# Startup load order in the attention phase: later x batches, their layer-norm statistics, and the zero fill of the key stack

A Trainium2 kernel in raw Bass, reviewed for correctness before it was run.

## The reference

~~~python
import numpy as np
import jax
import jax.numpy as jnp
def _softmax(x, axis=-1):
    return jax.nn.softmax(x, axis=axis)
def _gelu(x):
    return jax.nn.gelu(x, approximate=True)
def _silu(x):
    return jax.nn.silu(x)
def _sigmoid(x):
    return jax.nn.sigmoid(x)
def _layernorm(x, axis=-1, eps=1e-05):
    m = jnp.mean(x, axis=axis, keepdims=True)
    v = jnp.var(x, axis=axis, keepdims=True)
    return (x - m) / jnp.sqrt(v + eps)
def _scatter_add(tgt, idx, src, axis=0):
    return tgt.at[idx].add(src)
def _segment_sum(src, seg, n):
    return jax.ops.segment_sum(src, seg, n)
kernel_name = 'mk_xattn_ffn_d1_seqx_r4_258176'
def setup_inputs(seed: int=0):
    np.random.seed(seed)
    _w = jnp.asarray
    def _rec_inputs():
        import jax
        import jax.numpy as jnp
        _rk = jax.random.key(seed)
        x = -1.394e-06 + 0.9999 * jax.random.normal(jax.random.fold_in(_rk, 1), (32, 100, 256), jnp.float32)
        _lenS = 100 - jax.random.randint(jax.random.fold_in(_rk, 7), (32,), 0, max(1, 100 // 4) + 1, jnp.int32)
        _lenS2 = 361 - jax.random.randint(jax.random.fold_in(_rk, 8), (32,), 0, max(1, 361 // 4) + 1, jnp.int32)
        _ctx_1024P = jax.random.normal(jax.random.fold_in(_rk, 11), (32, 16, 256), jnp.float32)
        _ctx_1024c = jax.random.dirichlet(jax.random.fold_in(_rk, 511), 0.3 * jnp.ones((16,), jnp.float32), (32, 361))
        _ctx_1024t = jnp.einsum('bsk,bkd->bsd', _ctx_1024c, _ctx_1024P)
        _ctx_1024t = _ctx_1024t * jax.lax.rsqrt(jnp.mean(jnp.square(_ctx_1024t)) + 1e-12) * 0.953939
        ctx_1024 = -0.000292821 + 1.00034 * (_ctx_1024t + 0.3 * jax.random.normal(jax.random.fold_in(_rk, 611), (32, 361, 256), jnp.float32))
        return (x, ctx_1024)
    x, ctx_1024 = _rec_inputs()
    def _L0_xattn_setup():
        import jax, jax.numpy as jnp
        import numpy as np
        NUM_HEADS = 16
        D_MODEL = 256
        LN_EPS = 1e-05
        key = jax.random.key(seed)
        ks = jax.random.split(key, 10)
        B, S, D = (2, 512, D_MODEL)
        s = 1.0 / np.sqrt(D)
        return {'encoded': jax.random.normal(ks[0], (B, S, D), jnp.float32), 'decoded': jax.random.normal(ks[1], (B, S, D), jnp.float32), 'Wq': jax.random.normal(ks[2], (D, D), jnp.float32) * s, 'bq': jax.random.normal(ks[3], (D,), jnp.float32) * s, 'Wk': jax.random.normal(ks[4], (D, D), jnp.float32) * s, 'bk': jax.random.normal(ks[5], (D,), jnp.float32) * s, 'Wv': jax.random.normal(ks[6], (D, D), jnp.float32) * s, 'bv': jax.random.normal(ks[7], (D,), jnp.float32) * s, 'gamma': jnp.ones((D,), jnp.float32), 'beta': jnp.zeros((D,), jnp.float32)}
    _L0_xattn_all = _L0_xattn_setup()
    _L0_xattn_in = {k: v for k, v in _L0_xattn_all.items() if k in ('Wq', 'bq', 'Wk', 'bk', 'Wv', 'bv', 'gamma', 'beta')}
    del _L0_xattn_all
    def _L0_ffn_setup():
        import jax, jax.numpy as jnp
        import numpy as np
        E = 8
        TOP_K = 2
        LN_EPS = 1e-05
        def _layernorm(x, g, b):
            mu = jnp.mean(x, axis=-1, keepdims=True)
            var = jnp.var(x, axis=-1, keepdims=True)
            return (x - mu) * jax.lax.rsqrt(var + LN_EPS) * g + b
        key = jax.random.key(seed)
        ks = jax.random.split(key, 4)
        B, T, H, HF = (4, 512, 256, 512)
        s_in = 1.0 / np.sqrt(H)
        s_hid = 1.0 / np.sqrt(HF)
        return {'x': jax.random.normal(ks[0], (B, T, H), dtype=jnp.float32), 'ln_g': jnp.ones((H,), dtype=jnp.float32), 'ln_b': jnp.zeros((H,), dtype=jnp.float32), 'rW': jax.random.normal(ks[1], (H, E), dtype=jnp.float32) * s_in, 'rb': jnp.zeros((E,), dtype=jnp.float32), 'W1': jax.random.normal(ks[2], (E, H, HF), dtype=jnp.float32) * s_in, 'b1': jnp.zeros((E, HF), dtype=jnp.float32), 'W2': jax.random.normal(ks[3], (E, HF, H), dtype=jnp.float32) * s_hid, 'b2': jnp.zeros((E, H), dtype=jnp.float32)}
    _L0_ffn_all = _L0_ffn_setup()
    _L0_ffn_in = {k: v for k, v in _L0_ffn_all.items() if k in ('ln_g', 'ln_b', 'rW', 'rb', 'W1', 'b1', 'W2', 'b2')}
    del _L0_ffn_all
    return {'x': x, 'ctx_1024': ctx_1024, 'L0_xattn_Wq': _L0_xattn_in['Wq'], 'L0_xattn_bq': _L0_xattn_in['bq'], 'L0_xattn_Wk': _L0_xattn_in['Wk'], 'L0_xattn_bk': _L0_xattn_in['bk'], 'L0_xattn_Wv': _L0_xattn_in['Wv'], 'L0_xattn_bv': _L0_xattn_in['bv'], 'L0_xattn_gamma': _L0_xattn_in['gamma'], 'L0_xattn_beta': _L0_xattn_in['beta'], 'L0_ffn_ln_g': _L0_ffn_in['ln_g'], 'L0_ffn_ln_b': _L0_ffn_in['ln_b'], 'L0_ffn_rW': _L0_ffn_in['rW'], 'L0_ffn_rb': _L0_ffn_in['rb'], 'L0_ffn_W1': _L0_ffn_in['W1'], 'L0_ffn_b1': _L0_ffn_in['b1'], 'L0_ffn_W2': _L0_ffn_in['W2'], 'L0_ffn_b2': _L0_ffn_in['b2']}
def reference(x, ctx_1024, L0_xattn_Wq, L0_xattn_bq, L0_xattn_Wk, L0_xattn_bk, L0_xattn_Wv, L0_xattn_bv, L0_xattn_gamma, L0_xattn_beta, L0_ffn_ln_g, L0_ffn_ln_b, L0_ffn_rW, L0_ffn_rb, L0_ffn_W1, L0_ffn_b1, L0_ffn_W2, L0_ffn_b2):
    import jax
    import jax.numpy as jnp
    def _L0_xattn_ref(encoded, decoded, Wq, bq, Wk, bk, Wv, bv, gamma, beta):
        import jax, jax.numpy as jnp
        import numpy as np
        NUM_HEADS = 16
        D_MODEL = 256
        LN_EPS = 1e-05
        B, Sq, D = decoded.shape
        H = NUM_HEADS
        dh = D // H
        q = decoded @ Wq.T + bq
        k = encoded @ Wk.T + bk
        v = encoded @ Wv.T + bv
        q = q.reshape(B, Sq, H, dh).transpose(0, 2, 1, 3)
        k = k.reshape(B, -1, H, dh).transpose(0, 2, 1, 3)
        v = v.reshape(B, -1, H, dh).transpose(0, 2, 1, 3)
        qk = jnp.einsum('bhqd,bhkd->bhqk', q, k)
        qk = jnp.where(jnp.isnan(qk), -jnp.inf, qk)
        attn = jax.nn.softmax(qk, axis=-1)
        attn = jnp.where(jnp.isnan(attn), 0.0, attn)
        v = jnp.where(jnp.isnan(v), 0.0, v)
        z = jnp.einsum('bhqk,bhkd->bhqd', attn, v)
        z = z.reshape(B, Sq, D)
        x = z + decoded
        mu = jnp.mean(x, axis=-1, keepdims=True)
        var = jnp.var(x, axis=-1, keepdims=True)
        return (x - mu) * jax.lax.rsqrt(var + LN_EPS) * gamma + beta
    def _L0_ffn_ref(x, ln_g, ln_b, rW, rb, W1, b1, W2, b2):
        import jax, jax.numpy as jnp
        import numpy as np
        E = 8
        TOP_K = 2
        LN_EPS = 1e-05
        def _layernorm(x, g, b):
            mu = jnp.mean(x, axis=-1, keepdims=True)
            var = jnp.var(x, axis=-1, keepdims=True)
            return (x - mu) * jax.lax.rsqrt(var + LN_EPS) * g + b
        z = _layernorm(x, ln_g, ln_b)
        logits = jnp.einsum('bth,he->bte', z, rW) + rb
        probs = jax.nn.softmax(logits, axis=-1)
        topv, topi = jax.lax.top_k(probs, TOP_K)
        mask = jnp.sum(jax.nn.one_hot(topi, E, dtype=probs.dtype) * topv[..., None], axis=-2)
        denom = jnp.maximum(jnp.sum(mask, axis=-1, keepdims=True), 1e-08)
        w = mask / denom
        hid = jax.nn.gelu(jnp.einsum('bth,ehf->btef', z, W1) + b1, approximate=False)
        outs = jnp.einsum('btef,efh->bteh', hid, W2) + b2
        mixed = jnp.sum(outs * w[..., None], axis=2)
        return x + mixed
    x = x + _L0_xattn_ref(ctx_1024, _layernorm(x, axis=-1), L0_xattn_Wq, L0_xattn_bq, L0_xattn_Wk, L0_xattn_bk, L0_xattn_Wv, L0_xattn_bv, L0_xattn_gamma, L0_xattn_beta)
    x = x + _L0_ffn_ref(_layernorm(x, axis=-1), L0_ffn_ln_g, L0_ffn_ln_b, L0_ffn_rW, L0_ffn_rb, L0_ffn_W1, L0_ffn_b1, L0_ffn_W2, L0_ffn_b2)
    return x
_drawn_inputs = setup_inputs
def setup_inputs(seed=0):
    import zlib
    import numpy as np
    out = dict(_drawn_inputs(seed))
    spreads = {'L0_xattn_gamma': (1.0, 0.2),
     'L0_xattn_beta': (0.0, 0.1),
     'L0_ffn_ln_g': (1.0, 0.2),
     'L0_ffn_ln_b': (0.0, 0.1),
     'L0_ffn_rb': (0.0, 0.1),
     'L0_ffn_b1': (0.0, 0.461),
     'L0_ffn_b2': (0.0, 0.312)}
    factors = {'L0_xattn_bk': 8.0}
    for name, (base, spread) in spreads.items():
        noise = np.random.default_rng([zlib.crc32(name.encode()), seed]).standard_normal(out[name].shape)
        drawn = base * np.exp(spread * noise) if base else spread * noise
        out[name] = jnp.asarray(drawn.astype(out[name].dtype))
    for name, factor in factors.items():
        out[name] = (out[name] * factor).astype(out[name].dtype)
    return out
~~~

## The kernel before

This version passed the check below.

Parts that the change does not touch are left out, as marked.

~~~python
import concourse.bass as bass
from concourse import mybir
from contextlib import ExitStack
FP32 = mybir.dt.float32
BF16 = mybir.dt.bfloat16
I32 = mybir.dt.int32
U32 = mybir.dt.uint32
ALU = mybir.AluOpType
ACT = mybir.ActivationFunctionType
AXIS = mybir.AxisListType
B, Q, D = 32, 100, 256
KEYS = 361
H, DH = 16, 16
E, HF = 8, 512
EPS = 1e-5
KT = 3
KPAD = KT * 128
LAST = KEYS - 2 * 128
PROD = [0, 0, 0, 1, 1, 2]
QPART = [0, 1, 2, 0, 1, 0]
ROWS = 16 * len(PROD)
MROW = 125
QPAD = 128
G = 4
NG = G * KT
TINY = 1e-30
FIRST = 4
X_LOADS = [slice(0, FIRST), slice(FIRST, 12), slice(12, 22), slice(22, B)]
X_PER = {-1: 10, 0: 5, 1: 5}
X_PARTS = [slice(0, FIRST), slice(FIRST, 12), slice(12, B)]
SCORES_LAG, GUARD_LAG, VALUES_LAG = 4, 5, 7
NT = (2 * B * Q + E * 127) // 128
ROW = D + 2
CH = 16
class Batch:
    def __init__(self, turn, c):
        self.index = turn * 3 + c if c or isinstance(turn, int) else turn * 3
        self.slot = c % 3
        self.turn = turn + c // 3 if c // 3 else turn
        self.known = isinstance(turn, int)
    def valid(self):
        return not self.known or 0 <= self.index < B
class Tile:
    def __init__(self, turn, c):
        self.known = isinstance(turn, int)
        self.base, self.c = turn, c
        self.index = turn * 4 + c if c or self.known else turn * 4
        self.slot = c % 2
        self.ring = c % 4
        self.pair = turn * 2 + c // 2 if c // 2 or self.known else turn * 2
        self.turn = turn + c // 4 if c // 4 else turn
    def later(self, n):
        return Tile(self.base, self.c + n)
def after(eng, sem, value):
    if isinstance(value, int) and value <= 0:
        return
    eng.wait_ge(sem, value)
def lagging(turn, i, s, lag):
    return Batch(turn, i + (s - lag) // NG), (s - lag) % NG
def pipeline(eng, iteration, first=1, last=9):
    for i in range(-3, 3 * first):
        iteration(0, i)
    with eng.Fori(first, last) as turn:
        for r in range(3):
            iteration(turn, r)
    for i in range(3 * last, 35):
        iteration(0, i)
def build(nc, x, ctx_t, wq_t, bq, wk_t, bk, wv_t, bv, gamma, beta, ln_g, ln_b, rw, rb, w1, b1, w2, b2,
          ident_d, route_c, sum_c, zscr, zf_d, odd_d, out):
    es = ExitStack()
    with es:
        def sem(name):
            return es.enter_context(nc.semaphore(name))
        def sb(stack, name, shape, dt=FP32):
            return stack.enter_context(nc.sbuf_tensor(name, shape, dt))
        def pb(stack, name, shape, dt=FP32):
            return stack.enter_context(nc.psum_tensor(name, shape, dt))
        x_all = sb(es, "x_all", [Q, B, D])
        logits = sb(es, "logits", [Q, B, E])
        rw_s = sb(es, "rw_s", [128, 2, E])
        rb_s = sb(es, "rb_s", [Q, E])
        w1_s = sb(es, "w1_s", [128, 2, E, HF])
        ident = sb(es, "ident", [128, 128])
        mean0 = sb(es, "mean0", [Q, B])
        rstd0 = sb(es, "rstd0", [Q, B])
        x_loaded = [sem(f"x_loaded{k}") for k in range(4)]
        k_const, q_const, v_const, tail_const = sem("k_const"), sem("q_const"), sem("v_const"), sem("tail_const")
        ones_loaded = sem("ones_loaded")
        stacks_zeroed = sem("stacks_zeroed")
        w1_loaded = sem("w1_loaded")
        x2_step = sem("x2_step")
        zeros_written = sem("zeros_written")
        memsets, pad_written, ones_written = sem("memsets"), sem("pad_written"), sem("ones_written")
        ln0_step = sem("ln0_step")
        stats0_done = sem("stats0_done")
        x2_stored = sem("x2_stored")
        wt = sb(es, "wt", [Q, 2, B])
        att = ExitStack()
        with att:
            stats0 = sb(att, "stats0", [Q, B, 6])
            ln0 = [sb(att, f"ln0_{k}", [Q, B]) for k in range(4)]
            ct = sb(att, "ct", [128, 3, 2, KPAD])
            wq_s = sb(att, "wq_s", [128, 2, D])
            wk_s = sb(att, "wk_s", [128, 2, D])
            wv_s = sb(att, "wv_s", [128, 2, D])
            bq_s = sb(att, "bq_s", [128, 2])
            bk_s = sb(att, "bk_s", [128, 2])
            bv_s = sb(att, "bv_s", [128, D])
            row_c = [sb(att, f"row_c{k}", [Q, D]) for k in range(4)]
            drow = sb(att, "drow", [Q, D])
            dt_s = sb(att, "dt_s", [128, 2, Q])
            q_part = sb(att, "q_part", [128, 3, 3, 2, QPAD], BF16)
            q_rest = sb(att, "q_rest", [128, 2, Q])
            k_part = sb(att, "k_part", [128, 3, 3, 2, KEYS], BF16)
            zero_rows = sb(att, "zero_rows", [MROW - ROWS, 8 * QPAD], BF16)
            ones_row = sb(att, "ones_row", [128 - MROW, KEYS], BF16)
            k_rest = sb(att, "k_rest", [128, 2, KEYS])
            k_stack = sb(att, "k_stack", [128, 3, H, KEYS], BF16)
            q_stack = sb(att, "q_stack", [128, 3, H, QPAD], BF16)
            v_raw = sb(att, "v_raw", [128, KT * H, DH])
            v_neg = sb(att, "v_neg", [128, KT * H, DH])
# ... lines 122 to 162 left out
            k_rest_ready, low_ready = sem("k_rest_ready"), sem("low_ready")
            v_biased, v_neg_ready, v_ready = sem("v_biased"), sem("v_neg_ready"), sem("v_ready")
            s_row_done, max_done = sem("s_row_done"), sem("max_done")
            mt_done, m_step = sem("mt_done"), sem("m_step")
            s_t_done, exp_done, p_ready, pv_done = sem("s_t_done"), sem("exp_done"), sem("p_ready"), sem("pv_done")
            zt_copied, zrow_done, z_step, tail_step = sem("zt_copied"), sem("zrow_done"), sem("z_step"), sem("tail_step")
            zf_stored = [sem(f"zf_stored{k}") for k in range(3)]
            norm_ready, rstd_ready, pool_step, zf_ready = sem("norm_ready"), sem("rstd_ready"), sem("pool_step"), sem("zf_ready")
            norm_ready_y, u_normalised, norm_ready_t = sem("norm_ready_y"), sem("u_normalised"), sem("norm_ready_t")
            POOL_STEPS = 3
            u_ready, nb_ready = sem("u_ready"), sem("nb_ready")
            rstd0_ready, nb0_ready, td_ready, xbeta_ready = sem("rstd0_ready"), sem("nb0_ready"), sem("td_ready"), sem("xbeta_ready")
            zft_done, zft_copied, logits_done, logits_ready = sem("zft_done"), sem("zft_copied"), sem("logits_done"), sem("logits_ready")
            M_STEPS = 2
            m_high_ready, m_mid_ready = sem("m_high_ready"), sem("m_mid_ready")
            ROW_SLOTS, h = [], 0
            for n in ROW_COUNTS:
                ROW_SLOTS.append(tuple(range(h, h + n)))
                h += n
            STACK_LOADS = 16 * len(PROD)
            Z_STEPS = 3
            blk = att.enter_context(nc.Block())
            @blk.sync
            def _(sp):
                sp.dma_start(wk_s[:], wk_t).then_inc(k_const, 16)
                sp.wait_ge(pad_written, 1)
                sp.dma_start(ct[:, 0, :, 0:KEYS], ctx_t[0]).then_inc(ctx_loaded[0], 16)
                sp.dma_start(bk_s[:], bk).then_inc(k_const, 16)
                sp.dma_start(ct[:, 1, :, 0:KEYS], ctx_t[1]).then_inc(ctx_loaded[1], 16)
                sp.dma_start(wv_s[:], wv_t).then_inc(v_const, 16)
                sp.dma_start(bv_s[:], bv.unsqueeze(0).broadcast_to([128, D])).then_inc(v_const, 16)
                sp.wait_ge(zeros_written, 1)
                sp.dma_start(k_stack[ROWS:MROW].rearrange("r s h k -> r (s h k)").rearrange("r (a n) -> r a n", n=2 * KEYS),
                             zero_rows[:, 0:2 * KEYS].unsqueeze(1).broadcast_to([MROW - ROWS, 3 * H // 2, 2 * KEYS])).then_inc(stacks_zeroed, 16)
                sp.dma_start(q_stack[ROWS:MROW].rearrange("r s h k -> r (s h k)").rearrange("r (a n) -> r a n", n=8 * QPAD),
                             zero_rows[:, 0:8 * QPAD].unsqueeze(1).broadcast_to([MROW - ROWS, 3 * H // 8, 8 * QPAD])).then_inc(stacks_zeroed, 16)
                sp.dma_start(ct[:, 2, :, 0:KEYS], ctx_t[2]).then_inc(ctx_loaded[2], 16)
                sp.wait_ge(pad_written, 2)
                def later_loads():
                    sp.wait_ge(ones_written, 1)
                    sp.dma_start(k_stack[MROW:128].rearrange("r s h k -> r (s h) k"),
                                 ones_row[:].unsqueeze(1).broadcast_to([128 - MROW, 3 * H, KEYS])).then_inc(ones_loaded, 16)
                    for dst, src in zip(row_c, (gamma, beta, ln_g, ln_b)):
                        sp.dma_start(dst[:], src.unsqueeze(0).broadcast_to([Q, D])).then_inc(tail_const, 16)
                    sp.dma_start(rw_s[:], rw.rearrange("(c p) e -> p c e", p=128)).then_inc(tail_const, 16)
                    sp.dma_start(rb_s[:], rb.unsqueeze(0).broadcast_to([Q, E])).then_inc(tail_const, 16)
                def iteration(turn, i):
                    n, w, m, d, f = (Batch(turn, i + k) for k in (4, 2, 1, -1, -3))
                    if f.valid():
                        sp.wait_ge(zf_ready, f.index + 1)
                        sp.dma_start(zf_d[f.index, :, 0:D], zf_s[:, f.slot]).then_inc(zf_stored[f.slot], 16)
                        sp.wait_ge(x2_step, f.index + 1)
                        sp.dma_start(out[f.index], x_all[:, f.index]).then_inc(x2_stored, 16)
                    if n.known and i == -1:
                        later_loads()
                    def load_ctx():
                        after(sp, v_done, 2 * (n.index - 2))
                        sp.dma_start(ct[:, n.slot, :, 0:KEYS], ctx_t[n.index]).then_inc(ctx_loaded[n.slot], 16)
                    if n.valid() and not (n.known and n.index <= 3):
                        load_ctx()
                    if w.valid():
                        sp.wait_ge(low_ready, 2 * w.index + 1)
                        after(sp, s_t_done, NG * w.index - NG * 2)
                        for g, s in enumerate(PROD):
                            sp.dma_start(k_stack[g:ROWS:len(PROD), w.slot].rearrange("r h k -> r (h k)"),
                                         k_part[:, w.slot, s].rearrange("p t k -> p (t k)")).then_inc(k_stacked[w.slot], 16)
                        sp.wait_ge(low_ready, 2 * w.index + 2)
                        for g, s in enumerate(QPART):
                            sp.dma_start(q_stack[g:ROWS:len(PROD), w.slot].rearrange("r h k -> r (h k)"),
                                         q_part[:, w.slot, s].rearrange("p t k -> p (t k)")).then_inc(q_stacked[w.slot], 16)
                    if n.known and n.index == 3:
                        load_ctx()
# ... lines 235 to 237 left out
                    if m.valid():
                        sp.wait_ge(m_step, M_STEPS * m.index + M_STEPS)
                        for s in range(3):
                            sp.dma_start(q_stack[MROW + s:MROW + s + 1, m.slot, :, 0:Q], m_part[:, s]).then_inc(m_stacked[m.slot], 16)
                    if d.valid():
                        sp.wait_ge(z_stored[d.slot], 16 * d.turn + 16)
# ... lines 244 to 252 left out
            def _(pool):
                nc.gpsimd.memset(zero_rows[:], 0.0).then_inc(zeros_written, 1)
                for n, (dst, fill) in enumerate(((half[:], -0.5), (v_aug[:, :, :, DH:32], 0.0), (v_aug[:, :, :, DH:DH + 1], 1.0))):
                    nc.gpsimd.memset(dst, fill).then_inc(memsets, 1)
                    pool.wait_ge(memsets, n + 1)
                g = nc.gpsimd
                def inverse_deviation_x(k):
                    pool.wait_ge(ln0_step, 8 * (k + 1))
                    g.tensor_tensor(rstd0[:, X_PARTS[k]], ln0[0][:, X_PARTS[k]], half[:].broadcast_to([Q, X_PARTS[k].stop - X_PARTS[k].start]), ALU.pow).then_inc(rstd0_ready, 1)
                inverse_deviation_x(0)
                def iteration(turn, i):
                    a, b, e = (Batch(turn, i + k) for k in (3, 1, -2))
                    if a.known and i == 2:
                        for k in range(4):
                            pool.wait_ge(x_loaded[k], 16)
                        pool.wait_ge(tail_const, 16 * 6)
                    def inverse_deviation(k):
# ... lines 270 to 277 left out
                    if e.valid():
                        inverse_deviation(0)
                        g.tensor_tensor(xbeta[:], x_all[:, e.index, :], row_c[1][:], ALU.add).then_inc(xbeta_ready, 1)
                    if e.valid():
                        pool.wait_ge(norm_ready_y, e.index + 1)
# ... lines 283 to 295 left out
                    if e.valid():
                        inverse_deviation(2)
                        g.tensor_tensor(x_all[:, e.index, :], y[:], u[:], ALU.add).then_inc(x2_step, 1)
                        pool.wait_ge(norm_ready_t, e.index + 1)
                        g.tensor_tensor(t1[:], t1[:], row_c[2][:], ALU.mult).then_inc(pool_step, 1)
# ... lines 301 to 311 left out
            def _(pe):
                def project(b, item):
                    def earlier(n):
                        return min(b.index + n, B) if b.known else b.index + n
                    if item < 4:
# ... lines 317 to 321 left out
                        if c == 0:
# ... lines 323 to 326 left out
                            else:
                                after(pe, q_rest_ready, 2 * b.index)
                        last = nc.tensor.matmul(pj[1 - t][:, 0:KEYS], wk_s[:, c, t * 128:t * 128 + 128],
                                                ct[:, b.slot, c, 0:KEYS], start=(c == 0), stop=(c == 1))
                        if c == 1:
                            last.then_inc(k_done, 1)
# ... lines 333 to 337 left out
                        for c in range(2):
                            last = nc.tensor.transpose(pj[0][:, c * Q:c * Q + Q], drow[:, c * 128:c * 128 + 128], ident[0:Q, 0:Q])
                        last.then_inc(dt_done, 1)
                    elif item < 7:
                        t = item - 5
                        if t == 0:
                            pe.wait_ge(dt_copied, b.index + 1)
                        for c in range(2):
                            last = nc.tensor.matmul(pj[0][:, t * Q:t * Q + Q], wq_s[:, c, t * 128:t * 128 + 128],
                                                    dt_s[:, c, :], start=(c == 0), stop=(c == 1))
                        if t == 1:
                            last.then_inc(q_done, 1)
                    else:
                        kt = item - 7
                        if b.known and b.index == 0:
                            pe.wait_ge(v_const, 32)
                        if kt == 0:
                            pe.wait_ge(k_rest_ready, 2 * earlier(2) - 1)
                        elif kt == 2:
                            pe.wait_ge(q_rest_ready, 2 * earlier(2))
                        bank = pj[1 - kt // 2]
                        for c in range(2):
                            last = nc.tensor.matmul(bank[:, kt % 2 * D:kt % 2 * D + D], ct[:, b.slot, c, kt * 128:kt * 128 + 128],
                                                    wv_s[:, c, :], start=(c == 0), stop=(c == 1))
                        if kt > 0:
                            last.then_inc(v_done, 1)
                def score_rows(b, h):
                    if h == 0:
                        pe.wait_ge(q_stacked[b.slot], STACK_LOADS * b.turn + STACK_LOADS)
                        pe.wait_ge(k_stacked[b.slot], STACK_LOADS * b.turn + STACK_LOADS)
                    if h == 0 and b.known and b.index == 0:
                        pe.wait_ge(stacks_zeroed, 32)
                    after(pe, max_done, H * b.index + h - 1)
                    nc.tensor.matmul(s_row[h % 2][:, 0:KEYS], q_stack[0:MROW, b.slot, h, :],
                                     k_stack[0:MROW, b.slot, h, 0:KEYS], start=True, stop=True).then_inc(s_row_done, 1)
                def max_transposed(b, d):
                    pe.wait_ge(max_done, H * b.index + H)
                    if d.valid():
                        pe.wait_ge(z_step, Z_STEPS * (d.index + 1))
                    else:
                        after(pe, m_step, M_STEPS * b.index)
                    nc.tensor.transpose(tr[0:H, 0:Q], negmax[:], ident[0:Q, 0:Q]).then_inc(mt_done, 1)
                def scores(b, g):
                    if g == 0:
                        if b.known and b.index == 0:
                            pe.wait_ge(ones_loaded, 16)
                        pe.wait_ge(m_stacked[b.slot], 48 * b.turn + 48)
                    after(pe, exp_done, NG * b.index + g - 1)
                    kt = g % KT
                    n = LAST if kt == KT - 1 else 128
                    for j in range(4):
                        h = 4 * (g // KT) + j
                        last = nc.tensor.matmul(s_t[g % 2][0:n, j * Q:j * Q + Q], k_stack[:, b.slot, h, kt * 128:kt * 128 + n],
                                                q_stack[:, b.slot, h, 0:Q], start=True, stop=True)
                    last.then_inc(s_t_done, 1)
                def values(b, g):
                    if g == 0:
                        pe.wait_ge(v_ready, b.index + 1)
                        after(pe, zt_copied, b.index)
                    pe.wait_ge(p_ready, NG * b.index + g + 1)
                    kt, grp = g % KT, g // KT
                    n = LAST if kt == KT - 1 else 128
                    for j in range(4):
                        last = nc.tensor.matmul(zt[32 * j:32 * j + 32, grp * Q:grp * Q + Q], v_aug[0:n, b.slot, kt * H + 4 * grp + j, :],
                                                p_t[0:n, g % 4, j * Q:j * Q + Q], start=(kt == 0), stop=(kt == KT - 1))
# ... lines 403 to 457 left out
            def _(act):
                def copy_parts(a, item):
# ... lines 460 to 467 left out
                            nc.scalar.activation(q_part[:, a.slot, 0, t, 0:Q], pj[0][:, t * Q:t * Q + Q], ACT.Identity,
                                                 bias=bq_s[:, t:t + 1]).then_inc(qh_ready, 1)
                    elif item < 4:
                        t = item - 2
                        act.wait_ge(k_done, 2 * a.index + 1 + t)
                        if t == 0:
                            after(act, k_stacked[a.slot], STACK_LOADS * a.turn)
                        nc.scalar.activation(k_part[:, a.slot, 0, t, :], pj[1 - t][:, 0:KEYS], ACT.Identity,
                                             bias=bk_s[:, t:t + 1]).then_inc(kh_ready, 1)
                    elif item == 4:
                        act.wait_ge(q_rest_ready, 2 * a.index + 2)
                        nc.scalar.activation(q_part[:, a.slot, 1, :, 0:Q], q_rest[:], ACT.Copy).then_inc(qm_ready, 1)
                    elif item == 5:
                        act.wait_ge(k_rest_ready, 2 * a.index + 2)
                        nc.scalar.activation(k_part[:, a.slot, 1], k_rest[:], ACT.Copy).then_inc(km_ready, 1)
                def normalised(b, dst, ready):
                    nc.scalar.activation(dst[:], x_all[:, b.index, :], ACT.Identity, bias=nb0[:, bass.ds(b.index, 1)],
                                         scale=rstd0[:, bass.ds(b.index, 1)]).then_inc(ready, 1)
                def apply_norm(b, nth):
                    act.wait_ge(nb_ready, 3 * b.index + nth + 1)
                    dst, src, ready = ((y, u, norm_ready_y), (u, y, u_normalised), (t1, u, norm_ready_t))[nth]
                    nc.scalar.activation(dst[:], src[:], ACT.Identity, bias=nb[:], scale=rstd[:]).then_inc(ready, 1)
                def exponentials(b, g):
                    act.wait_ge(s_t_done, NG * b.index + g + 1)
                    after(act, pv_done, NG * b.index + g - 3)
                    n = LAST if g % KT == KT - 1 else 128
                    nc.scalar.activation(p_t[0:n, g % 4, :], s_t[g % 2][0:n, 0:4 * Q], ACT.Exp).then_inc(exp_done, 1)
                xv = x.rearrange("b q d -> q b d")
                act.dma_start(x_all[:, X_LOADS[0], :], xv[:, X_LOADS[0], :]).then_inc(x_loaded[0], 16)
                act.dma_start(ident[:], ident_d).then_inc(q_const, 16)
                act.dma_start(wq_s[:], wq_t).then_inc(q_const, 16)
                act.dma_start(bq_s[:], bq).then_inc(q_const, 16)
                for k in range(1, 4):
                    act.dma_start(x_all[:, X_LOADS[k], :], xv[:, X_LOADS[k], :]).then_inc(x_loaded[k], 16)
                act.wait_ge(k_const, 32)
                def iteration(turn, i):
                    a, b, d, e, f = (Batch(turn, i + k) for k in (3, 1, -1, -2, -3))
                    if a.known and i == -3:
                        act.wait_ge(q_const, 48)
                    if a.known and i in (1, 2):
                        act.wait_ge(nb0_ready, i + 1)
                    for s in range(NG):
                        if a.valid() and s == (5 if a.known and a.index == 0 else X_SLOTS[0]):
                            if a.known and a.index == 0:
                                act.wait_ge(nb0_ready, 1)
                            normalised(a, drow, d_ready)
                        n, g = lagging(turn, i, s, SCORES_LAG)
                        if n.valid():
                            exponentials(n, g)
                        if d.valid() and s == Z_SLOTS[0]:
                            act.wait_ge(pv_done, NG * d.index + NG)
                            after(act, zrow_done, d.index)
                            nc.scalar.activation(zt_s[:], zt[:, 0:G * Q], ACT.Copy).then_inc(zt_copied, 1)
                        if f.valid() and s == F_SLOTS[1]:
                            act.wait_ge(zft_done, f.index + 1)
                            nc.scalar.activation(zft[:], tr[:, 0:2 * Q], ACT.Copy).then_inc(zft_copied, 1)
                        if a.valid():
                            for item in ACT_ITEMS.get(s, ()):
                                copy_parts(a, item)
                        if d.valid() and s == X_SLOTS[1]:
                            normalised(d, td, td_ready)
                        if e.valid() and s in NORM_SLOTS:
                            apply_norm(e, NORM_SLOTS.index(s))
                        if b.valid() and s == MAX_STEPS[0]:
                            act.wait_ge(mt_done, b.index + 1)
                            p = Batch(turn, i)
                            if p.valid():
                                act.wait_ge(m_stacked[p.slot], 48 * p.turn + 48)
                            nc.scalar.activation(m_part[:, 0], tr[0:H, 0:Q], ACT.Copy).then_inc(m_high_ready, 1)
                        if b.valid() and s == MAX_STEPS[2]:
                            act.wait_ge(m_step, M_STEPS * b.index + 1)
                            nc.scalar.activation(m_part[:, 1], m_rest[:], ACT.Copy).then_inc(m_mid_ready, 1)
                pipeline(act, iteration)
            @blk.vector
            def _(dve):
                v = nc.vector
                v.memset(ct[:, :, :, KEYS:KPAD], 0.0).then_inc(pad_written, 1)
                v.memset(ones_row[:], 1.0).then_inc(ones_written, 1)
                v.memset(q_part[:, :, :, :, Q:QPAD].rearrange("p a s t k -> p (a s t) k"), 0.0).then_inc(pad_written, 1)
# ... lines 547 to 551 left out
                def x_sums(batches):
                    for b in batches:
                        v.bn_stats(stats0[:, b, :], x_all[:, b, :]).then_inc(stats0_done, 1)
                def x_variance(k):
                    part = X_PARTS[k]
# ... lines 557 to 567 left out
                def x_offset(k):
                    part = X_PARTS[k]
                    dve.wait_ge(rstd0_ready, k + 1)
                    v.scalar_tensor_tensor(nb0[:, part], mean0[:, part], -1.0, rstd0[:, part], ALU.mult, ALU.mult).then_inc(nb0_ready, 1)
                dve.wait_ge(x_loaded[0], 16)
                x_sums(range(B)[X_LOADS[0]])
                def projections(a, item):
                    if item == 1:
# ... lines 576 to 580 left out
                    elif item < 4:
                        t = item - 2
                        dve.wait_ge(kh_ready, 2 * a.index + 1 + t)
                        after(dve, low_ready, 2 * a.index - 1)
                        v.scalar_tensor_tensor(k_rest[:, t], pj[1 - t][:, 0:KEYS], bk_s[:, t:t + 1], k_part[:, a.slot, 0, t, :],
                                               ALU.add, ALU.subtract).then_inc(k_rest_ready, 1)
                    elif item == 4:
                        dve.wait_ge(v_done, 2 * a.index + 1)
                        bias2 = bv_s[:, :].unsqueeze(1).broadcast_to([128, 2, D])
                        v.tensor_tensor(v_raw[:, 0:2 * H, :].rearrange("p (t h) d -> p t (h d)", t=2), pj[1][:, :].rearrange("p (t n) -> p t n", t=2),
                                        bias2, ALU.add).then_inc(v_biased, 1)
# ... lines 592 to 600 left out
                def row_max(b, h):
                    dve.wait_ge(s_row_done, H * b.index + h + 1)
                    if h == 0:
                        after(dve, mt_done, b.index)
                    v.tensor_reduce(negmax[:, h:h + 1], s_row[h % 2][0:Q, 0:KEYS], AXIS.X, ALU.max, negate=True).then_inc(max_done, 1)
                def max_rest(b):
                    dve.wait_ge(m_high_ready, b.index + 1)
# ... lines 608 to 622 left out
                def z_normalised(b):
                    dve.wait_ge(z_step, Z_STEPS * b.index + 2)
                    p = Batch(b.turn, b.slot - 1) if not b.known else Batch(0, b.index - 1)
                    if p.valid():
                        dve.wait_ge(z_stored[p.slot], 16 * p.turn + 16)
                    v.tensor_tensor(zn[:], heads[:, :, 0:DH], rden[:].unsqueeze(2).broadcast_to([Q, H, DH]),
                                    ALU.mult).then_inc(z_step, 1)
                def statistics(b, nth):
# ... lines 631 to 645 left out
                TAIL = 6
# ... lines 647 to 649 left out
                def iteration(turn, i):
                    a, b, d, e, f = (Batch(turn, i + k) for k in (3, 1, -1, -2, -3))
                    for s in range(NG):
# ... lines 653 to 665 left out
                        if a.known and i == -3 and s == 5:
                            x_offset(0)
                        if a.known and i in (-1, 0, 1) and s < X_PER[i]:
                            b0 = 12 + sum(X_PER[j] for j in range(-1, i)) + s
                            for k in (2, 3):
                                if b0 == X_LOADS[k].start:
                                    dve.wait_ge(x_loaded[k], 16)
                            x_sums(range(b0, b0 + 1))
                        r = b if DVE_ITEMS.get(s, 0) >= 4 else a
# ... lines 675 to 697 left out
                    if a.known and i == -3:
                        dve.wait_ge(x_loaded[1], 16)
                        x_sums(range(B)[X_LOADS[1]])
                        x_variance(1)
                    if a.known and i == -2:
# ... lines 703 to 708 left out
        with ffn:
# ... lines 710 to 765 left out
            def _(sp):
# ... lines 767 to 770 left out
                sp.dma_start(b1_s[:], b1).then_inc(w2_loaded, 16)
                sp.dma_start(b2_s[:], b2.unsqueeze(0).broadcast_to([128, E, D])).then_inc(w2_loaded, 16)
                sp.wait_ge(zeros_ready, 1)
                sp.dma_start(odd_d.rearrange("b q d -> (b q d)").rearrange("(p r n) -> p r n", p=128, n=640),
                             zeros[:].unsqueeze(1).broadcast_to([128, B * Q * D // (128 * 640), 640])).then_inc(odd_zeroed, 16)
                sp.wait_ge(gates_ready, 2)
                sp.dma_start(zf_d[:, :, D:ROW].rearrange("b q c -> q b c"), wq2[:]).then_inc(gates_stored, 16)
# ... lines 778 to 867 left out
            def _(pool):
                for m in range(2 * B // CH):
                    pool.wait_ge(tile_hot_ready, m + 1)
                    number = lanes[:, m * CH:m * CH + CH].unsqueeze(2).broadcast_to([Q, CH, NT])
                    nc.gpsimd.tensor_tensor(picked[:, m % 2, :, 0, :], tile_hot[:, m % 2], number, ALU.mult).then_inc(number_ready, 1)
                gathers = [pool.alloc_register(f"gathers{k}") for k in range(2)]
# ... lines 874 to 907 left out
            def _(dve):
# ... lines 909 to 914 left out
                def over_e(t):
                    return t.unsqueeze(2).broadcast_to([Q, B, E])
                v.memset(zeros[:], 0.0).then_inc(zeros_ready, 1)
                revb = rev.unsqueeze(1).broadcast_to([Q, B, E])
                step(v.tensor_reduce(col[0][:], logits[:], AXIS.X, ALU.max))
                step(v.tensor_tensor(big[1][:], logits[:], over_e(col[0][:]), ALU.subtract))
# ... lines 921 to 950 left out
                count = cum[at][:, 15 + B, :]
                step(v.tensor_tensor(over[:], count.unsqueeze(2).broadcast_to([Q, E, B]), steps.unsqueeze(1).broadcast_to([Q, E, B]), ALU.is_gt))
                step(v.tensor_reduce(ends[0][:, 4:], over[:], AXIS.X, ALU.add))
                en = 0
# ... lines 955 to 957 left out
                step(v.tensor_scalar(first[:], ends[en][:, 3:3 + E], 128.0, None, ALU.mult))
                step(v.tensor_tensor(past[:], lanes[:, 0:NT].unsqueeze(2).broadcast_to([Q, NT, E]),
                                     ends[en][:, 4:].unsqueeze(1).broadcast_to([Q, NT, E]), ALU.is_ge))
                step(v.tensor_reduce(te[:], past[:], AXIS.X, ALU.add))
                step(v.tensor_scalar(te_i[:], te[:], float(E - 1), None, ALU.min))
                step(v.tensor_tensor(big[1][:], cum[at][:, 15:15 + B, :], first[:].unsqueeze(1).broadcast_to([Q, B, E]), ALU.add))
                step(v.tensor_tensor(big[1][:].rearrange("q b e -> q (b e)"), p_r[0:Q, 0:B * E], big[1][:].rearrange("q b e -> q (b e)"), ALU.add))
                for c in range(2):
# ... lines 966 to 972 left out
                for m in range(2 * B // CH):
                    c, b0, h = m * CH // B, m * CH % B, m % 2
                    def part(t, w):
                        return t[:, c, b0:b0 + CH].unsqueeze(2).broadcast_to([Q, CH, w])
                    if m >= 2:
                        dve.wait_ge(picked_done, m - 1)
                    v.tensor_tensor(tile_hot[:, h], lanes[:, 0:NT].unsqueeze(1).broadcast_to([Q, CH, NT]), part(tile_of, NT), ALU.is_equal).then_inc(tile_hot_ready, 1)
                    v.tensor_tensor(lane_hot[:, h], lanes.unsqueeze(1).broadcast_to([Q, CH, 128]), part(lane, 128), ALU.is_equal).then_inc(lane_hot_ready, 1)
                dve.wait_ge(picked_done, 2 * B // CH)
                step(v.tensor_copy(idx_t[0][:], p_y[0][:, 0:NT]))
# ... lines 983 to 1033 left out
TAIL_SLOTS = (2, 6, 9)
NORM_SLOTS = (4, 8, 11)
MAX_SLOT = 10
MAX_STEPS = (10, 10, 10, 11)
Z_SLOTS = (6, 8, 9)
F_SLOTS = (3, 4, 5, 6)
X_SLOTS = (0, 8)
PROJECTIONS = {0: (7,), 1: (8,), 2: (9,), 3: (0, 1), 4: (2, 3), 6: (4,), 7: (5,), 8: (6,)}
ACT_ITEMS = {3: (2,), 4: (3,), 6: (0, 5), 8: (1,), 10: (4,)}
DVE_ITEMS = {2: 4, 3: 5, 4: 2, 5: 3, 6: 6, 9: 1}
ROW_COUNTS = (0, 2, 2, 2, 2, 2, 2, 2, 2, 0, 0, 0)
def kernel(**inputs):
# ... lines 1046 to 1053 left out
    arrays = {
        "x": p["x"],
        "ctx_t": np.ascontiguousarray(ctx.transpose(0, 2, 1).reshape(B, 2, 128, KEYS).transpose(0, 2, 1, 3)),
        "wq_t": lay(p["xattn_Wq"][order]), "bq": p["xattn_bq"][order].reshape(2, 128).T,
        "wk_t": lay(p["xattn_Wk"][order]), "bk": p["xattn_bk"][order].reshape(2, 128).T,
# ... lines 1059 to 1063 left out
        "route_c": np.concatenate([np.tile(np.concatenate([np.arange(E, 0, -1), 128 * np.arange(B), np.arange(128)]), (Q, 1)),
# ... lines 1065 to 1068 left out
    args = {k: nc.dram_tensor("in_" + k, a.shape, mybir.dt.from_np(a.dtype), kind="ExternalInput").ap() for k, a in arrays.items()}
    args["zscr"] = nc.dram_tensor("zscr", [3, H, Q, DH], FP32, kind="Internal").ap()
    args["zf_d"] = nc.dram_tensor("zf_d", [B, Q, ROW], FP32, kind="Internal").ap()
    args["odd_d"] = nc.dram_tensor("odd_d", [B, Q, D], FP32, kind="Internal").ap()
    args["out"] = nc.dram_tensor("out_x", [B, Q, D], FP32, kind="ExternalOutput").ap()
# ... lines 1074 to 1077 left out
~~~

## The change

The change shortens the path to the first batch's scores by taking work off the DMA queues and the vector engine that batch 0 does not need. The zero fill of `k_stack` is split. Slot 0 is cleared at the start, and slots 1 and 2 are cleared in `later_loads` under their own semaphore, which the tensor engine awaits before batch 1. The x loads for batches 12 to 31 are issued by the scalar engine at iteration -1 instead of at the start, and their `bn_stats` move to iterations 0 and 1, ten each.

~~~diff
--- before.py
+++ after.py
@@ -25,9 +25,9 @@
 NG = G * KT
 TINY = 1e-30
 FIRST = 4
 X_LOADS = [slice(0, FIRST), slice(FIRST, 12), slice(12, 22), slice(22, B)]
-X_PER = {-1: 10, 0: 5, 1: 5}
+X_PER = {-1: 0, 0: 10, 1: 10}
 X_PARTS = [slice(0, FIRST), slice(FIRST, 12), slice(12, B)]
 SCORES_LAG, GUARD_LAG, VALUES_LAG = 4, 5, 7
 NT = (2 * B * Q + E * 127) // 128
 ROW = D + 2
@@ -85,9 +85,9 @@
         rstd0 = sb(es, "rstd0", [Q, B])
         x_loaded = [sem(f"x_loaded{k}") for k in range(4)]
         k_const, q_const, v_const, tail_const = sem("k_const"), sem("q_const"), sem("v_const"), sem("tail_const")
         ones_loaded = sem("ones_loaded")
-        stacks_zeroed = sem("stacks_zeroed")
+        stacks_zeroed, others_zeroed = sem("stacks_zeroed"), sem("others_zeroed")
         w1_loaded = sem("w1_loaded")
         x2_step = sem("x2_step")
         zeros_written = sem("zeros_written")
         memsets, pad_written, ones_written = sem("memsets"), sem("pad_written"), sem("ones_written")
@@ -191,15 +191,18 @@
                 sp.dma_start(ct[:, 1, :, 0:KEYS], ctx_t[1]).then_inc(ctx_loaded[1], 16)
                 sp.dma_start(wv_s[:], wv_t).then_inc(v_const, 16)
                 sp.dma_start(bv_s[:], bv.unsqueeze(0).broadcast_to([128, D])).then_inc(v_const, 16)
                 sp.wait_ge(zeros_written, 1)
-                sp.dma_start(k_stack[ROWS:MROW].rearrange("r s h k -> r (s h k)").rearrange("r (a n) -> r a n", n=2 * KEYS),
-                             zero_rows[:, 0:2 * KEYS].unsqueeze(1).broadcast_to([MROW - ROWS, 3 * H // 2, 2 * KEYS])).then_inc(stacks_zeroed, 16)
+                def zero_keys(slots, done):
+                    stack = k_stack[ROWS:MROW, slots].rearrange("r s h k -> r (s h k)").rearrange("r (a n) -> r a n", n=2 * KEYS)
+                    sp.dma_start(stack, zero_rows[:, 0:2 * KEYS].unsqueeze(1).broadcast_to([MROW - ROWS, stack.shape[1], 2 * KEYS])).then_inc(done, 16)
+                zero_keys(slice(0, 1), stacks_zeroed)
                 sp.dma_start(q_stack[ROWS:MROW].rearrange("r s h k -> r (s h k)").rearrange("r (a n) -> r a n", n=8 * QPAD),
                              zero_rows[:, 0:8 * QPAD].unsqueeze(1).broadcast_to([MROW - ROWS, 3 * H // 8, 8 * QPAD])).then_inc(stacks_zeroed, 16)
                 sp.dma_start(ct[:, 2, :, 0:KEYS], ctx_t[2]).then_inc(ctx_loaded[2], 16)
                 sp.wait_ge(pad_written, 2)
                 def later_loads():
+                    zero_keys(slice(1, 3), others_zeroed)
                     sp.wait_ge(ones_written, 1)
                     sp.dma_start(k_stack[MROW:128].rearrange("r s h k -> r (s h) k"),
                                  ones_row[:].unsqueeze(1).broadcast_to([128 - MROW, 3 * H, KEYS])).then_inc(ones_loaded, 16)
                     for dst, src in zip(row_c, (gamma, beta, ln_g, ln_b)):
@@ -366,8 +369,10 @@
                         pe.wait_ge(q_stacked[b.slot], STACK_LOADS * b.turn + STACK_LOADS)
                         pe.wait_ge(k_stacked[b.slot], STACK_LOADS * b.turn + STACK_LOADS)
                     if h == 0 and b.known and b.index == 0:
                         pe.wait_ge(stacks_zeroed, 32)
+                    if h == 0 and b.known and b.index == 1:
+                        pe.wait_ge(others_zeroed, 16)
                     after(pe, max_done, H * b.index + h - 1)
                     nc.tensor.matmul(s_row[h % 2][:, 0:KEYS], q_stack[0:MROW, b.slot, h, :],
                                      k_stack[0:MROW, b.slot, h, 0:KEYS], start=True, stop=True).then_inc(s_row_done, 1)
                 def max_transposed(b, d):
@@ -496,17 +501,19 @@
                 act.dma_start(x_all[:, X_LOADS[0], :], xv[:, X_LOADS[0], :]).then_inc(x_loaded[0], 16)
                 act.dma_start(ident[:], ident_d).then_inc(q_const, 16)
                 act.dma_start(wq_s[:], wq_t).then_inc(q_const, 16)
                 act.dma_start(bq_s[:], bq).then_inc(q_const, 16)
-                for k in range(1, 4):
-                    act.dma_start(x_all[:, X_LOADS[k], :], xv[:, X_LOADS[k], :]).then_inc(x_loaded[k], 16)
+                act.dma_start(x_all[:, X_LOADS[1], :], xv[:, X_LOADS[1], :]).then_inc(x_loaded[1], 16)
                 act.wait_ge(k_const, 32)
                 def iteration(turn, i):
                     a, b, d, e, f = (Batch(turn, i + k) for k in (3, 1, -1, -2, -3))
                     if a.known and i == -3:
                         act.wait_ge(q_const, 48)
                     if a.known and i in (1, 2):
                         act.wait_ge(nb0_ready, i + 1)
+                    if a.known and i == -1:
+                        for k in (2, 3):
+                            act.dma_start(x_all[:, X_LOADS[k], :], xv[:, X_LOADS[k], :]).then_inc(x_loaded[k], 16)
                     for s in range(NG):
                         if a.valid() and s == (5 if a.known and a.index == 0 else X_SLOTS[0]):
                             if a.known and a.index == 0:
                                 act.wait_ge(nb0_ready, 1)
~~~

## The check

The check is the build for the chip, then a run in the instruction-level simulator with its race detector on. The run must end, and the outputs must be finite and agree with the reference within bounds. The ways it can end:

A. it passes
B. a data race: two accesses to the same memory (SBUF, PSUM or DRAM) that nothing orders, a PSUM bank conflict among them
C. a semaphore race: a wait that different increments can meet, or an increment or clear that is not ordered with a wait and can change what the wait sees
D. deadlock or hang: instructions wait on each other for ever, whether the build finds the cycle, the simulator stops, or the run times out
E. NaN or inf turns up in an output or on the way
F. wrong values: finite, but they differ from the reference by more than the check allows
G. a read of memory that was never written or still holds another tile's data, or an access out of bounds
H. the build refuses the kernel: no space, an operand or instruction that the hardware rules do not allow, or a check of the builder such as low-precision accumulation
I. the chip stops the program with an error

## The review, before the run

**Zero fill of `k_stack`, rows 96 to 124.** This is the riskiest area, because a missed region would feed unwritten data to a matmul.
- Slot 0 is [29, 1, 16, 361], or 5776 elements per row. Split by n = 722 that gives a = 8. Slots 1 and 2 hold 11552 elements, so a = 16. `stack.shape[1]` makes the broadcast source match in both cases.
- Slots 1 and 2 are adjacent within a row, so the merge `(s h k)` stays regular. The union of the two fills is the old region.
- Other writers use different partitions. The stack loads write `g:ROWS:len(PROD)` (below 96), and the ones row writes `MROW:128`.

**Who reads it, and what orders the reads.**
- `score_rows` is the first reader of each slot. Batch 0 waits `stacks_zeroed` at 32, which is still two DMAs of 16 (slot 0 of the keys, and all of `q_stack`).
- Batch 1 waits `others_zeroed` at 16, which has one DMA and no other increment.
- Batch 2 uses slot 2 and follows batch 1 in the tensor engine's program order, so that one wait covers it.
- `scores` reads all 128 rows only after `score_rows` of the same batch.
- The guard needs `b.known`. `pipeline` unrolls i = -3 to 2, so batch 1, reached at i = 0 if b is i + 1 as on the other engines, is a known index. Inside `Fori` the test short-circuits.

**Source of the late fill.** `zero_rows` is written by one memset. SP passed `sp.wait_ge(zeros_written, 1)` before either `zero_keys` call. The tensor engine's wait also finishes the DMA before the attention buffers are released.

**Deadlock through SP.** `later_loads` runs at SP's i = -1, after batch 0's stack loads and before batch 1's. It gains a DMA and no wait. Batch 1's rows need it, and nothing before it needs batch 1's rows.

**x loads moved to ACT i = -1.**
- The condition `a.known and i == -1` holds exactly once, so `x_loaded[2]` and `x_loaded[3]` each reach 16 once. The Trainium skill's DMA page says the full 16 means all data landed, and each load has its own semaphore.
- DVE first asks for `x_loaded[2]` at i = 0, s = 0, and for `x_loaded[3]` at i = 1, s = 0. ACT reaches the start of i = -1 after work for batches 0 and 1, which needs nothing from DVE's i = 0.
- Pool's wait on all four semaphores is at i = 2, later still.
- No visible code touches x_all[:, 12:32] earlier. ACT's `normalised` uses batches 2 and 3 at i = -1 and 0, and batch 4 at i = 1.
- From i = 2 on, ACT is behind `act.wait_ge(nb0_ready, i + 1)`, that is 3. This follows the statistics and therefore both loads.

**Statistics counts.**
- X_PER is now {-1: 0, 0: 10, 1: 10}, and NG = 12 leaves room for ten steps.
- At i = 0, b0 = 12 + 0 + s, covering 12 to 21. At i = 1, b0 = 12 + 10 + s, covering 22 to 31. All 20 batches appear once.
- The load waits test b0 == 12 and b0 == 22. Both values are hit first in their group, and no batch of the second load is read before its wait.

**Least trusted place.** The call of `x_variance(2)` is in lines not shown. The last sum now runs at i = 1, s = 9, where before it ran at s = 4. A call inside the step loop at s = 5 to 8 of i = 1 would run too early. The visible layout argues against that: `x_variance(1)` and the `i == -2` branch sit after the step loop. The six hidden lines after that branch fit `x_offset(1)`, a branch for i = 1 with part 2, and the pipeline call. ACT needs part 2 only at i = 2, so an end-of-iteration call is still in time.

**Safe in a line each.**
- One more semaphore is unlikely to exhaust the semaphores.
- No dtype, matmul shape or PSUM bank changes.
- The arithmetic is the same as before.

Chances: A 91%, B 2%, C 1%, D 3%, E 0.5%, F 0.5%, G 1%, H 1%, I 0%.

Forecast: A.

## The result

The version passed the check. It also gave the right result on a Trainium2 chip.

## An earlier try

An earlier version of this change failed with a semaphore race:

~~~text
SemaphoreRace: PE (I-1197) waits for semaphore $109 stacks_zeroed >= 32, which can be met by SP (I-60) (incremented it to 16), SP (I-61) (incremented it to 32) and also by SP (I-61) (incremented it to 32), SP (I-78) (incremented it to 48): on hardware the wait may pass after either.
~~~

From that version to this one:

~~~diff
--- before.py
+++ after.py
@@ -80,19 +80,19 @@
         rw_s = sb(es, "rw_s", [128, 2, E])
         rb_s = sb(es, "rb_s", [Q, E])
         w1_s = sb(es, "w1_s", [128, 2, E, HF])
         ident = sb(es, "ident", [128, 128])
         mean0 = sb(es, "mean0", [Q, B])
         rstd0 = sb(es, "rstd0", [Q, B])
         x_loaded = [sem(f"x_loaded{k}") for k in range(4)]
         k_const, q_const, v_const, tail_const = sem("k_const"), sem("q_const"), sem("v_const"), sem("tail_const")
         ones_loaded = sem("ones_loaded")
-        stacks_zeroed = sem("stacks_zeroed")
+        stacks_zeroed, others_zeroed = sem("stacks_zeroed"), sem("others_zeroed")
         w1_loaded = sem("w1_loaded")
         x2_step = sem("x2_step")
         zeros_written = sem("zeros_written")
         memsets, pad_written, ones_written = sem("memsets"), sem("pad_written"), sem("ones_written")
         ln0_step = sem("ln0_step")
         stats0_done = sem("stats0_done")
         x2_stored = sem("x2_stored")
         wt = sb(es, "wt", [Q, 2, B])
         att = ExitStack()
@@ -186,28 +186,28 @@
             def _(sp):
                 sp.dma_start(wk_s[:], wk_t).then_inc(k_const, 16)
                 sp.wait_ge(pad_written, 1)
                 sp.dma_start(ct[:, 0, :, 0:KEYS], ctx_t[0]).then_inc(ctx_loaded[0], 16)
                 sp.dma_start(bk_s[:], bk).then_inc(k_const, 16)
                 sp.dma_start(ct[:, 1, :, 0:KEYS], ctx_t[1]).then_inc(ctx_loaded[1], 16)
                 sp.dma_start(wv_s[:], wv_t).then_inc(v_const, 16)
                 sp.dma_start(bv_s[:], bv.unsqueeze(0).broadcast_to([128, D])).then_inc(v_const, 16)
                 sp.wait_ge(zeros_written, 1)
-                def zero_keys(slots):
+                def zero_keys(slots, done):
                     stack = k_stack[ROWS:MROW, slots].rearrange("r s h k -> r (s h k)").rearrange("r (a n) -> r a n", n=2 * KEYS)
-                    sp.dma_start(stack, zero_rows[:, 0:2 * KEYS].unsqueeze(1).broadcast_to([MROW - ROWS, stack.shape[1], 2 * KEYS])).then_inc(stacks_zeroed, 16)
-                zero_keys(slice(0, 1))
+                    sp.dma_start(stack, zero_rows[:, 0:2 * KEYS].unsqueeze(1).broadcast_to([MROW - ROWS, stack.shape[1], 2 * KEYS])).then_inc(done, 16)
+                zero_keys(slice(0, 1), stacks_zeroed)
                 sp.dma_start(q_stack[ROWS:MROW].rearrange("r s h k -> r (s h k)").rearrange("r (a n) -> r a n", n=8 * QPAD),
                              zero_rows[:, 0:8 * QPAD].unsqueeze(1).broadcast_to([MROW - ROWS, 3 * H // 8, 8 * QPAD])).then_inc(stacks_zeroed, 16)
                 sp.dma_start(ct[:, 2, :, 0:KEYS], ctx_t[2]).then_inc(ctx_loaded[2], 16)
                 sp.wait_ge(pad_written, 2)
                 def later_loads():
-                    zero_keys(slice(1, 3))
+                    zero_keys(slice(1, 3), others_zeroed)
                     sp.wait_ge(ones_written, 1)
                     sp.dma_start(k_stack[MROW:128].rearrange("r s h k -> r (s h) k"),
                                  ones_row[:].unsqueeze(1).broadcast_to([128 - MROW, 3 * H, KEYS])).then_inc(ones_loaded, 16)
                     for dst, src in zip(row_c, (gamma, beta, ln_g, ln_b)):
                         sp.dma_start(dst[:], src.unsqueeze(0).broadcast_to([Q, D])).then_inc(tail_const, 16)
                     sp.dma_start(rw_s[:], rw.rearrange("(c p) e -> p c e", p=128)).then_inc(tail_const, 16)
                     sp.dma_start(rb_s[:], rb.unsqueeze(0).broadcast_to([Q, E])).then_inc(tail_const, 16)
                 def iteration(turn, i):
                     n, w, m, d, f = (Batch(turn, i + k) for k in (4, 2, 1, -1, -3))
@@ -362,20 +362,22 @@
                         for c in range(2):
                             last = nc.tensor.matmul(bank[:, kt % 2 * D:kt % 2 * D + D], ct[:, b.slot, c, kt * 128:kt * 128 + 128],
                                                     wv_s[:, c, :], start=(c == 0), stop=(c == 1))
                         if kt > 0:
                             last.then_inc(v_done, 1)
                 def score_rows(b, h):
                     if h == 0:
                         pe.wait_ge(q_stacked[b.slot], STACK_LOADS * b.turn + STACK_LOADS)
                         pe.wait_ge(k_stacked[b.slot], STACK_LOADS * b.turn + STACK_LOADS)
-                    if h == 0 and b.known and b.index < 2:
-                        pe.wait_ge(stacks_zeroed, (32, 48)[b.index])
+                    if h == 0 and b.known and b.index == 0:
+                        pe.wait_ge(stacks_zeroed, 32)
+                    if h == 0 and b.known and b.index == 1:
+                        pe.wait_ge(others_zeroed, 16)
                     after(pe, max_done, H * b.index + h - 1)
                     nc.tensor.matmul(s_row[h % 2][:, 0:KEYS], q_stack[0:MROW, b.slot, h, :],
                                      k_stack[0:MROW, b.slot, h, 0:KEYS], start=True, stop=True).then_inc(s_row_done, 1)
                 def max_transposed(b, d):
                     pe.wait_ge(max_done, H * b.index + H)
                     if d.valid():
                         pe.wait_ge(z_step, Z_STEPS * (d.index + 1))
                     else:
                         after(pe, m_step, M_STEPS * b.index)
~~~

## Which parts matter

Each of these was run through the same check:

- the change without its part at lines 500 to 509 (from `for k in range(1, 4):`) of the kernel before: passed the check

## Why

**The zero fill of `k_stack` and its semaphores.** Rows 96 to 124 of `k_stack` are now filled by two DMAs. The first clears slot 0 at the start. The second, in `later_loads`, clears slots 1 and 2. With n = 722 they hold 8 and 16 pieces per row, together the 24 pieces of the old fill, so no byte is left out.

The earlier try decides what matters here. It had the same two fills, but both raised `stacks_zeroed`, and the tensor engine waited for 32 at batch 0 and 48 at batch 1. Three DMAs of 16 then shared one semaphore: the slot 0 fill, the `q_stack` fill and the late fill. On SP, batch 0's stack loads come at i = -2 and `later_loads` at i = -1, with no wait on the tensor engine's batch 0 scores between them. The late fill could be in flight when the tensor engine waited.

The tool found that the wait for 32 "can be met by SP (I-60) (incremented it to 16), SP (I-61) (incremented it to 32) and also by SP (I-61) (incremented it to 32), SP (I-78) (incremented it to 48)". By code order, I-60, I-61 and I-78 read as the slot 0 fill, the `q_stack` fill and the late fill. This wait alone does not show that the slot 0 fill has landed before batch 0's matmul reads `k_stack[0:MROW, ...]`.

In this version `stacks_zeroed` receives exactly two increments of 16, and the wait is for 32, the full total. `others_zeroed` receives one increment of 16, and the wait is for 16. Neither wait can be met by any other set of DMAs. Batch 2 reads slot 2 with no wait of its own on the fill. The tensor engine passes the batch 1 wait earlier in program order, and that single DMA covers both slots.

Dropping `pe.wait_ge(others_zeroed, 16)` would leave the late fill's own semaphore with no wait on it (not run).

**The x loads on the scalar engine.** Loads 2 and 3 are issued once, at `a.known and i == -1`, each with its own semaphore. The vector engine asks for them at b0 == 12 (i = 0, s = 0) and b0 == 22 (i = 1, s = 0). Before its i = -1 the scalar engine prepares only batches 0 and 1, and nothing it needs for them follows the vector engine's i = 0. The run without this part, with all x loads issued at the start, also passed. Either of these two places of issue therefore passes the check.

**The statistics counts.** `X_PER` sums to 20 either way. At i = 0 the batches are 12 to 21, and at i = 1 they are 22 to 31. Ten steps fit in NG = 12. A sum of 19 would leave batch 31's statistics unwritten, and 21 would index past `B` (not run).

**What stays open.** The call of `x_variance(2)` is in left-out lines. The pass shows that it works with the sums ending at i = 1, s = 9, but not where it stands. No run shows whether the change saves time.

## On a chip

This version also gave the right result on a Trainium2 chip. One right run samples one set of DMA completion times; the ordering at other timings rests on the code, where `stacks_zeroed`, `others_zeroed` and the moved loads' `x_loaded` semaphores are each waited for at their full total, and on the DMA page of the Trainium skill, which says that only the full count means the data has landed.

## The review in hindsight

The forecast was right. The deciding step was the count of increments for each semaphore: `stacks_zeroed` at 32 is "still two DMAs of 16", and `others_zeroed` at 16 "has one DMA and no other increment". That closes the ambiguity which the earlier try failed on.

The count of batches 12 to 31, with the two load waits at 12 and 22, also held. The run without the moved loads agrees that the statistics work with either place of issue.

One real weakness is that the review counted the increments without saying why the late fill needs its own semaphore. A reader could take the second one for tidiness and merge the two, which is the failing version. The least trusted place it named, the hidden `x_variance(2)` call, was a fair doubt about lines not shown, and it did no harm.

## What to carry to other kernels

When a DMA is split and one half is moved later, check whether the halves still raise one semaphore. A wait for part of the total is ambiguous as soon as another DMA on that semaphore, not ordered after the counted increments, may already be in flight, because a later DMA's increments can stand in for an earlier one's. Give the late part its own semaphore, and order the first reader of that part behind a wait for it, or wait for the whole total. Then list the increments of each semaphore and confirm that only one set of them can reach the awaited value.
